# A change to a kernel

A Trainium2 kernel in Tile for eight cores. Each change is traced through the code before it is run; then its result is given, and at the end why.

## The inputs

From the reference program:

~~~python
kernel_name = 'mk_adj_preln_d4_adj_r2_2ba728'
~~~

The reference program's inputs, by name, type and shape, before any split over the cores:

~~~text
x: bfloat16 [4096, 128]
adj: bfloat16 [4096, 4096]
L0_gnn_W_in: bfloat16 [128, 128]
L0_gnn_W_out: bfloat16 [128, 128]
L1_gnn_W: bfloat16 [128, 128]
L1_gnn_b: bfloat16 [128]
L2_gnn_W: bfloat16 [128, 128]
L2_gnn_b: bfloat16 [128]
L3_gnn_W: bfloat16 [128, 128]
L3_gnn_b: bfloat16 [128]
~~~

## The kernel

This version passes the check below.

~~~python
from concourse import bass, mybir
from concourse.masks import make_identity
BF = mybir.dt.bfloat16
F32 = mybir.dt.float32
ACT = mybir.ActivationFunctionType
ALU = mybir.AluOpType
EPS = 1e-5
NC_ = 8
T = 4
def input_shard_spec():
    rows = ("core_a", "core_b", "hbm")
    return {"adj": (rows, None), "x": (rows, None)}
def kernel(tc, ins, outs):
    nc = tc.nc
    out = outs[0]
    groups = [list(range(NC_))]
    with (
        tc.sbuf_pool(name="sb", bufs=1) as sb,
        tc.sbuf_pool(name="wk", bufs=4) as wk,
        tc.psum_pool(name="ps", bufs=2) as ps,
        tc.psum_pool(name="pz", bufs=1) as pz,
        tc.tile_pool(name="dr", bufs=1, space=bass.MemoryType.DRAM) as dr,
        tc.manual_schedule(
            engines={
                mybir.EngineType.PE, mybir.EngineType.SP, mybir.EngineType.Pool,
                mybir.EngineType.DVE, mybir.EngineType.Activation,
            }
        ),
    ):
        tab = sb.tile([128, 1], F32, name="tab")
        nc.vector.memset(tab[:], 0.0)
        tab2 = sb.tile([128, 1], BF, name="tab2")
        nc.scalar.activation(tab[:], tab[:], ACT.Silu)
        x_bf = sb.tile([128, T, 128], BF, name="x_bf")
        nc.sync.dma_start(
            out=x_bf[:].rearrange("p (h s) f -> p h s f", h=2),
            in_=ins["x"][:, :].rearrange("(h p s) f -> p h s f", h=2, s=2),
        )
        w0 = sb.tile([128, 256], BF, name="w0")
        nc.scalar.dma_start(out=w0[:, 0:128], in_=ins["L0_gnn_W_in"][:, :])
        nc.scalar.dma_start(out=w0[:, 128:256], in_=ins["L0_gnn_W_out"][:, :])
        a = []
        for h in range(2):
            for cg in range(2):
                tiles = []
                for t in range(T):
                    t_ = sb.tile([128, 4, 256], BF, name=f"a{h}{cg}_{t}")
                    nc.sync.dma_start(
                        out=t_[:],
                        in_=ins["adj"][:, :].rearrange(
                            "(i p s) (c h j) -> i s h p c j", i=2, s=2, c=NC_, h=2
                        )[t // 2, t % 2, h, :, 4 * cg : 4 * cg + 4, :],
                    )
                    tiles.append(t_)
                a.append(tiles)
        warm = sb.tile([128, 512], BF, name="warm")
        nc.vector.memset(warm[:], 0.0)
        wps = pz.tile([128, 512], F32, name="wps", tag="z3")
        for k in range(6):
            nc.tensor.matmul(wps[:], warm[:, 0:128], warm[:], start=True, stop=True)
        idf = sb.tile([128, 128], F32, name="idf")
        make_identity(nc, idf[:])
        idb = sb.tile([128, 128], BF, name="idb")
        nc.vector.tensor_copy(idb[:], idf[:])
        e0 = sb.tile([128, 128], BF, name="e0")
        nc.vector.memset(e0[:], 0.0)
        nc.vector.memset(e0[0:1, :], 1.0)
        epsc = sb.tile([128, 1], F32, name="epsc")
        nc.vector.memset(epsc[:], EPS)
        mhalf = sb.tile([128, T], F32, name="mhalf")
        nc.vector.memset(mhalf[:], -0.5)
        xh = [sb.tile([128, 2, 128], F32, name=f"x{h}") for h in range(2)]
        xt = [xh[t // 2][:, t % 2, :] for t in range(T)]
        degp1_all = sb.tile([128, T], F32, name="degp1")
        degp1 = [degp1_all[:, t : t + 1] for t in range(T)]
        at_01 = [[sb.tile([128, 4, 128, 2], BF, name=f"at{g}_{t}") for t in range(2)] for g in range(4)]
        at_23 = [sb.tile([128, 4, 2, 128, 2], BF, name=f"at{g}_23") for g in range(4)]
        def at_pairs(g, t):
            return at_01[g][t][:] if t < 2 else at_23[g][:, :, t - 2]
        def at(c, jq, iq):
            return at_pairs(2 * (jq // 2) + c // 4, iq)[:, c % 4, :, jq % 2]
        SETS = [[(0, 3), (1, 0), (1, 1), (1, 2), (1, 3)], [(2, 0), (2, 2), (2, 3)]]
        BLK = SETS[0] + SETS[1]
        blk = [sb.tile([128, 4, len(u), 4, 32], F32, name=f"blk{k}") for k, u in enumerate(SETS)]
        stg = [sb.tile([128, 4, len(u), 4, 32], F32, name=f"stg{k}") for k, u in enumerate(SETS)]
        def place(g, t):
            return [(k, u.index((g, t))) for k, u in enumerate(SETS) if (g, t) in u][0]
        def pairs(g, t):
            return a[g][t][:].rearrange("p c j -> p (c j)").bitcast(F32)
        def block_transposes(g, t):
            k, n = place(g, t)
            nc.vector.transpose(blk[k][:, :, n], pairs(g, t).rearrange("p (c a s) -> p a c s", c=4, a=4))
        def block_move(engine, k, b, a_):
            o, i = (
                t_[k][32 * p : 32 * p + 32, q].rearrange("p u c r -> p (u c r)") for t_, p, q in ((stg, a_, b), (blk, b, a_))
            )
            if engine is nc.vector:
                o, i = o.bitcast(BF), i.bitcast(BF)
            engine.tensor_copy(out=o, in_=i)
        def block_order(g, t, copy):
            k, n = place(g, t)
            copy(at_pairs(g, t).rearrange("p c (b r) v -> p b c (r v)", b=4), stg[k][:, :, n].bitcast(BF))
        def at_piece(c, jq, h, q0, n):
            g = 2 * (jq // 2) + c // 4
            if h == 1:
                return [(slice(0, 2), at_23[g][:, c % 4, :, q0 : q0 + n, jq % 2])]
            return [(t, at_01[g][t][:, c % 4, q0 : q0 + n, jq % 2]) for t in range(2)]
        def rstd(var, n, name, dp1=None):
            ve = wk.tile([128, n], F32, name=name + "v")
            if dp1 is None:
                nc.vector.tensor_scalar(ve[:], var, EPS, None, ALU.add)
            else:
                nc.vector.scalar_tensor_tensor(ve[:], var, EPS, dp1, ALU.add, ALU.mult)
            rs = wk.tile([128, n], F32, name=name)
            nc.gpsimd.tensor_tensor(rs[:], ve[:], mhalf[:, 0:n], ALU.pow)
            return rs
        def layernorm(src, dst, dp1=None):
            st = wk.tile([128, 6], F32, name="st")
            nc.vector.bn_stats(st[:], src)
            mv = wk.tile([128, 2], F32, name="mv")
            nc.vector.bn_aggr(mv[:], st[:])
            rs = rstd(mv[:, 1:2], 1, "rs", dp1)
            tmp = wk.tile([128, 128], F32, name="lt")
            nc.vector.tensor_scalar(tmp[:], src, mv[:, 0:1], 0.0, ALU.subtract, ALU.max)
            nc.gpsimd.tensor_scalar(dst[:], tmp[:], rs[:], 1.0, ALU.mult, ALU.mult)
        def transposes(g, t, copy=True):
            a32 = pairs(g, t).rearrange("p (c q) -> p c q", c=4)
            tr = ps.tile([128, 4, 128], F32, name="tr", tag="tr")
            for c in range(4):
                nc.tensor.transpose(tr[:, c, :], a32[:, c, :], idf[:])
            late = lambda: nc.vector.tensor_copy(at_pairs(g, t).rearrange("p c i v -> p c (i v)").bitcast(F32), tr[:])
            return late() if copy else late
        gi = sb.tile([128, T, 130], BF, name="gi")
        go = [sb.tile([128, 2, 130], BF, name=f"go{k}") for k in range(2)]
        for t_ in [gi] + go:
            nc.vector.memset(t_[:, :, 128:130], 1.0)
        st0 = sb.tile([128, T, 6], F32, name="st0")
        mv0 = sb.tile([128, T, 2], F32, name="mv0")
        for k in range(T):
            nc.vector.bn_stats(st0[:, k, :], x_bf[:, k, :])
        for k in range(T):
            nc.vector.bn_aggr(mv0[:, k, :], st0[:, k, :])
        rs0 = rstd(mv0[:, :, 1], T, "rs0")
        h0 = sb.tile([128, T, 128], BF, name="h0")
        for k in range(T):
            nc.vector.tensor_scalar(h0[:, k, :], x_bf[:, k, :], mv0[:, k, 0:1], 0.0, ALU.subtract, ALU.max)
        transposes(0, 0)
        h0t_ps = [
            pz.tile([128, 2, 128], BF, name="h0t_ps0", tag="z0"), ps.tile([128, 2, 128], BF, name="h0t_ps1", tag="tr")
        ]
        h0t = [sb.tile([128, 2, 128], BF, name=f"h0t{k}") for k in range(2)]
        for k in range(2):
            for t in range(2):
                nc.tensor.transpose(h0t_ps[k][:, t, :], h0[:, 2 * k + t, :], idb[:])
            (nc.scalar.copy, nc.vector.tensor_copy)[k](h0t[k][:], h0t_ps[k][:])
        def times_w0(k, g_ps, lo):
            for t in range(2):
                nc.tensor.matmul(g_ps[:, t, :], h0t[k][:, t, :], w0[:, lo : lo + 128], start=True, stop=True)
        go_ps = [pz.tile([128, 2, 128], F32, name=f"go_ps{k}", tag=f"z{1 + k}") for k in range(2)]
        gi_ps = pz.tile([128, T, 128], F32, name="gi_ps", tag="z3")
        late = transposes(0, 1, copy=False)
        for k in range(2):
            times_w0(k, go_ps[k], 128)
        for t in range(2):
            nc.scalar.activation(go[0][:, t, 0:128], go_ps[0][:, t, :], ACT.Copy, scale=rs0[:, t : t + 1])
        nc.vector.tensor_tensor(
            go[1][:, :, 0:128], go_ps[1][:], rs0[:, 2:4].unsqueeze(2).broadcast_to([128, 2, 128]), ALU.mult
        )
        late()
        transposes(0, 2)
        for k in range(2):
            times_w0(k, gi_ps[:, 2 * k : 2 * k + 2, :], 0)
        for t in range(T):
            nc.gpsimd.tensor_copy(xt[t], x_bf[:, t, :])
        gall = sb.tile([128, NC_, T, 130], BF, name="gall")
        pmsg = [sb.tile([128, NC_, 2, 130], BF, name=f"pmsg{h}") for h in range(2)]
        pall = [sb.tile([128, NC_, 2, 130], BF, name=f"pall{h}") for h in range(2)]
        hall = [[sb.tile([128, NC_, 128], BF, name=f"h{l}_{t}") for t in range(T)] for l in range(4)]
        hown = [[sb.tile([128, 128], BF, name=f"o{l}_{t}") for t in range(T)] for l in range(4)]
        PIECES = ((0, 0, 64), (0, 64, 64), (1, 0, 64), (1, 64, 32), (1, 96, 32))
        fin = [
            t_[:].rearrange("p c t f -> p (c t f)")[:, 0 : NC_ * 256].rearrange("p (c s f) -> p c s f", c=NC_, s=2)
            for t_ in pall + [gall]
        ] + [sb.tile([128, NC_, 2, 128], BF, name=f"fin{k}")[:] for k in range(3, len(PIECES))]
        fpc = [sb.tile([128, 2, 128], BF, name=f"fpc{k}") for k in range(len(PIECES))]
        nc.gpsimd.memset(pmsg[1][:, :, :, 129:130], 0.0)
        shared = [gall[:], pall[0][:], pall[1][:]] + fin[3:] + [t_[:] for l in hall for t_ in l]
        with tc.collective(replica_groups=groups, shared_outs=shared, sems=24) as cc:
            sems = list(cc.sems)
            def gather(dst, src):
                s = sems.pop()
                inc = cc.remote_dma_broadcast_einops(dst, src, remote_sem=s, repeat="R p f -> S p R f")
                cc.wait_inc(s, inc, acquire=[dst])
            def exchange(dst, src):
                s = sems.pop()
                d, r = (t_[:].rearrange("p c a b -> p c (a b)") for t_ in (dst, src))
                inc = cc.remote_dma_broadcast_einops(d, r, remote_sem=s, rearrange="R P S F -> S P R F")
                cc.wait_inc(s, inc, acquire=[dst[:]])
            def partials(g, ks, tags, between=lambda t: None):
                h = g // 2
                pp = [(ps if tag[0] in "tp" else pz).tile([128, 2, 129], F32, name=f"p{tag}", tag=tag) for tag in tags]
                def mm(k, p, t, s):
                    a4 = a[g][t][:, k].rearrange("p (q s) -> p q s", s=2)
                    nc.tensor.matmul(
                        p[:, s, :], a4[:, :, s], go[t // 2][:, t % 2, 0:129], start=(t == 0), stop=(t == T - 1)
                    )
                for t in range(T):
                    between(t)
                    for k, p in zip(ks, pp):
                        mm(k, p, t, 0)
                for k, p in zip(ks, pp):
                    for t in range(T):
                        mm(k, p, t, 1)
                    nc.scalar.copy(pmsg[h][:, 4 * (g % 2) + k, :, 0:129], p[:])
            acc = []
            pending = []
            def tick():
                for p in list(pending):
                    p[0] -= 1
                    if p[0] <= 0:
                        pending.remove(p)
                        p[1]()
            def flush():
                while pending:
                    pending.sort(key=lambda p: p[0])
                    pending.pop(0)[1]()
            def start_steps(steps):
                for after, emit in steps:
                    if after == 0:
                        emit()
                    else:
                        pending.append([after, emit])
            def norm_steps(t0, iq, l, dis=True):
                st = wk.tile([128, 6], F32, name="st")
                mv = wk.tile([128, 2], F32, name="mv")
                ve = wk.tile([128, 1], F32, name="ve")
                rs = wk.tile([128, 1], F32, name="rs")
                tmp = wk.tile([128, 128], F32, name="lt")
                dst = hown[l][iq]
                def var_rstd():
                    if dis:
                        nc.vector.scalar_tensor_tensor(ve[:], mv[:, 1:2], EPS, degp1[iq], ALU.add, ALU.mult)
                    else:
                        nc.vector.tensor_scalar(ve[:], mv[:, 1:2], EPS, None, ALU.add)
                    nc.gpsimd.tensor_tensor(rs[:], ve[:], mhalf[:, 0:1], ALU.pow)
                def last():
                    nc.gpsimd.tensor_scalar(dst[:], tmp[:], rs[:], 1.0, ALU.mult, ALU.mult)
                    gather(hall[l][iq][:], dst[:])
                return [
                    (t0, lambda: nc.vector.bn_stats(st[:], xt[iq])),
                    (t0 + 5, lambda: nc.vector.bn_aggr(mv[:], st[:])),
                    (t0 + 8, var_rstd),
                    (t0 + 9, lambda: nc.vector.tensor_scalar(
                        tmp[:], xt[iq], mv[:, 0:1], 0.0, ALU.subtract, ALU.max)),
                    (t0 + 13, last),
                ]
            def a_gi(t, groups, first, last):
                n = 0
                for g in groups:
                    for c in range(4 * (g % 2), 4 * (g % 2) + 4):
                        for v in range(2):
                            jq = 2 * (g // 2) + v
                            nc.tensor.matmul(
                                acc[t][:], at(c, jq, t), gall[:, c, jq, 0:129],
                                start=(first and n == 0), stop=(last and n == 8 * len(groups) - 1),
                            )
                            n += 1
                            tick()
            def deg_step(dm, dg):
                return lambda: nc.vector.scalar_tensor_tensor(dm[:], dg[:], 0.0, dg[:], ALU.is_le, ALU.max)
            def col_sum(h):
                sps = ps.tile([128, 2, 130], F32, name="sps", tag="tr")
                for r in range(NC_):
                    nc.tensor.matmul(
                        sps[:].rearrange("p t f -> p (t f)"), idb[:], pall[h][:, r, :, :].rearrange("p t f -> p (t f)"),
                        start=(r == 0), stop=(r == NC_ - 1),
                    )
                    tick()
                    tick()
                return sps
            def col_ops(h, sps):
                dg = wk.tile([128, 2], F32, name="cdg")
                dm = wk.tile([128, 2], F32, name="cdm")
                def update(t):
                    k = t % 2
                    nc.vector.scalar_tensor_tensor(
                        xt[t], sps[:, k, 0:128], dm[:, k : k + 1], xt[t], ALU.mult, ALU.add
                    )
                return {
                    f"D{h}": lambda: nc.vector.tensor_reduce(
                        dg[:], pall[h][:, :, :, 128].rearrange("p c t -> p t c"), mybir.AxisListType.X, ALU.add),
                    f"M{h}": deg_step(dm, dg),
                    f"R{h}": lambda: nc.vector.reciprocal(dm[:], dm[:]),
                    f"u{2 * h}": lambda: update(2 * h),
                    f"u{2 * h + 1}": lambda: update(2 * h + 1),
                }
            def row_ops(t):
                dg = wk.tile([128, 1], F32, name="rdg")
                dm = wk.tile([128, 1], F32, name="rdm")
                norm = [step for _, step in norm_steps(0, t, 0, False)]
                return {
                    f"d{t}": lambda: nc.vector.tensor_copy(dg[:], acc[t][:, 128:129]),
                    f"m{t}": deg_step(dm, dg),
                    f"r{t}": lambda: nc.vector.reciprocal(dm[:], dm[:]),
                    f"x{t}": lambda: nc.vector.scalar_tensor_tensor(
                        xt[t], acc[t][:, 0:128], dm[:], xt[t], ALU.mult, ALU.add),
                    **{f"{c}{t}": step for c, step in zip("bavtg", norm)},
                    f"p{t}": lambda: nc.vector.tensor_scalar(degp1[t], dg[:], 1.0, None, ALU.add),
                }
            for t in range(T):
                nc.scalar.activation(gi[:, t, 0:128], gi_ps[:, t, :], ACT.Copy, scale=rs0[:, t : t + 1])
            for k in range(4):
                partials(0, [k], [("pp", "tr")[k % 2]])
            for u in SETS[0]:
                block_transposes(*u)
            nc.gpsimd.tensor_copy(tab2[:], a[2][0][:, 0, 0:1])
            gather(gall[:].rearrange("p c t f -> p c (t f)"), gi[:].rearrange("p t f -> p (t f)"))
            nc.gpsimd.memset(pmsg[0][:, :, :, 129:130], 0.0)
            partials(1, range(4), ["z0", "z1", "z2", "z3"])
            exchange(pall[0], pmsg[0])
            on_pool = [(0, b, b) for b in range(4)] + [(1, b, b) for b in range(4)]
            turns = [(b, a_) for b in range(4) for a_ in range(4) if a_ != b]
            on_pool[4:4] = [(0, *u) for u in turns[:6]]
            on_pool += [(1, *u) for u in turns[:2]]
            on_dve = [(0, *u) for u in turns[6:]] + [(1, *u) for u in turns[2:]]
            for u in on_pool[:10]:
                block_move(nc.gpsimd, *u)
            late = transposes(2, 1, copy=False)
            block_transposes(2, 0)
            late()
            block_transposes(2, 2)
            block_transposes(2, 3)
            for u in on_pool[10:]:
                block_move(nc.gpsimd, *u)
            for _ in range(2):
                block_move(nc.vector, *on_dve.pop(0))
            partials(2, range(4), ["z0", "z1", "z2", "z3"])
            def between(t):
                transposes(3, t)
                block_move(nc.vector, *on_dve.pop())
            partials(3, range(4), ["z0", "z1", "z2", "z3"], between)
            exchange(pall[1], pmsg[1])
            for u in on_dve:
                block_move(nc.vector, *u)
            acc += [pz.tile([128, 129], F32, name=f"acc{t}", tag=f"z{t}") for t in range(T)]
            def early(t):
                a_gi(t, [g for g in range(4) if (g, t) not in BLK], True, False)
            def rest(t):
                a_gi(t, [g for g in range(4) if (g, t) in BLK], False, True)
            for t in range(3):
                early(t)
            for g, t in sorted(BLK, key=lambda u: u[1]):
                block_order(g, t, nc.scalar.copy if (g, t) in ((1, 1), (1, 2), (1, 3), (0, 3)) else nc.vector.tensor_copy)
            w = []
            for l in (1, 2, 3):
                t_ = sb.tile([128, 128], BF, name=f"w{l}")
                nc.scalar.dma_start(out=t_[:], in_=ins[f"L{l}_gnn_W"][:, :])
                w.append(t_)
            brow = sb.tile([128, 3, 128], BF, name="brow")
            nc.gpsimd.memset(brow[:], 0.0)
            for k, l in enumerate((1, 2, 3)):
                nc.scalar.dma_start(out=brow[0:1, k, :], in_=ins[f"L{l}_gnn_b"][:].unsqueeze(0))
            bb = sb.tile([128, 128], BF, name="bb")
            nc.scalar.dma_start(out=bb[:], in_=ins["L1_gnn_b"][:].unsqueeze(0).broadcast_to([128, 128]))
            ops = col_ops(0, col_sum(0))
            rest(0)
            early(3)
            ops |= col_ops(1, col_sum(1))
            rest(1)
            rest(2)
            rest(3)
            for t in range(T):
                ops |= row_ops(t)
            order = "D0 D1 M0 M1 R0 R1 u0 u1 d0 m0 r0 x0 b0 a0 v0 t0 g0 u2 u3 d1 m1 r1 x1 b1 a1 v1 t1 g1 d2 m2 p0 r2 p1 x2 b2 d3 a2 m3 v2 r3 t2 g2 x3 b3 p2 a3 p3 v3 t3 g3"
            for name in order.split():
                ops[name]()
            def layer(l, blocks, own, finish):
                z, left = {}, {}
                for jq, iqs in blocks:
                    if callable(jq):
                        jq()
                        continue
                    for iq in iqs:
                        if iq not in z:
                            bank = iq % T
                            shape = [128, 128] if iq < T else [128, 2, PIECES[iq - T][2]]
                            z[iq] = pz.tile(shape, F32, name=f"z{l}{iq}", tag=f"z{bank}")
                            left[iq] = T
                        left[iq] -= 1
                    for c in range(NC_):
                        for iq in iqs:
                            first = left[iq] == T - 1 and c == 0
                            for n, (part, rhs) in enumerate(
                                [(slice(None), at(c, jq, iq))] if iq < T else at_piece(c, jq, *PIECES[iq - T])
                            ):
                                nc.tensor.matmul(
                                    z[iq][:, part], hall[l][jq][:, c, :], rhs, start=first and n == 0,
                                    stop=(left[iq] == 0 and c == NC_ - 1 and not own),
                                )
                            if iq < T or PIECES[iq - T][2] == 64 or c % 2:
                                tick()
                    for iq in iqs:
                        if left[iq] == 0:
                            if own and iq < T:
                                nc.tensor.matmul(z[iq][:], hown[l][iq][:], idb[:], start=False, stop=True)
                            elif own:
                                h, q0, n = PIECES[iq - T]
                                for k in range(2):
                                    nc.tensor.matmul(
                                        z[iq][:, k, :], hown[l][2 * h + k][:], idb[:, q0 : q0 + n],
                                        start=False, stop=(k == 1),
                                    )
                            start_steps(finish(iq, z[iq]))
            def tiles(iq, *names):
                return [wk.tile([128, 128], F32, name=n) for n in names]
            def norm_sqrt_steps(t0, iq, l, late):
                st = wk.tile([128, 6], F32, name="st")
                mv = wk.tile([128, 2], F32, name="mv")
                sq = wk.tile([128, 1], F32, name="sq")
                rs = wk.tile([128, 1], F32, name="rs")
                tmp = wk.tile([128, 128], F32, name="lt")
                dst = hown[l][iq]
                def root():
                    nc.scalar.activation(sq[:], mv[:, 1:2], ACT.Sqrt, bias=epsc[:], scale=1.0)
                    nc.vector.tensor_scalar(tmp[:], xt[iq], mv[:, 0:1], 0.0, ALU.subtract, ALU.max)
                def last():
                    nc.vector.tensor_scalar(dst[:], tmp[:], rs[:], dis[:, iq : iq + 1], ALU.mult, ALU.mult)
                    gather(hall[l][iq][:], dst[:])
                return [
                    (t0, lambda: nc.vector.bn_stats(st[:], xt[iq])),
                    (t0 + 4, lambda: nc.vector.bn_aggr(mv[:], st[:])),
                    (t0 + 6, root),
                    (t0 + 10 + late, lambda: nc.vector.reciprocal(rs[:], sq[:])),
                    (t0 + 12 + late, last),
                ]
            def w_steps(z, k, iq, bias=False, t0=8):
                zt = wk.tile([128, 128], BF, name="zt")
                zw = ps.tile([128, 128], F32, name="zw", tag=("tr", "pp")[iq % 2])
                def copy():
                    if k == 0:
                        nc.scalar.copy(zt[:], z[:])
                    else:
                        nc.vector.tensor_tensor(zt[:], z[:], dis_row[:, :, iq], ALU.mult)
                def add():
                    nc.tensor.matmul(zw[:], e0[:], brow[:, k, :], start=True, stop=False)
                def mm():
                    nc.tensor.matmul(zw[:], zt[:], w[k][:], start=not bias, stop=True)
                return zw, [(0, copy)] + [(2, add)] * bias + [(t0 - bias, mm)]
            def fin_1a(iq, z):
                zw, steps = w_steps(z, 0, iq)
                (zb,) = tiles(iq, "zb")
                def act():
                    nc.scalar.activation(hown[1][iq][:], zb[:], ACT.Silu)
                    gather(hall[1][iq][:], hown[1][iq][:])
                return steps + [
                    (9, lambda: nc.vector.tensor_tensor(zb[:], zw[:], bb[:], ALU.add)),
                    (13, act),
                ]
            def fin_1b(iq, z):
                zw, steps = w_steps(z, 0, iq, bias=True)
                (sl,) = tiles(iq, "sl")
                def act():
                    nc.scalar.activation(sl[:], zw[:], ACT.Silu)
                    if iq == T - 1:
                        nc.scalar.activation(tab[:], epsc[:], ACT.Sqrt)
                return steps + [
                    (9, act),
                    (13, lambda: nc.vector.tensor_tensor(xt[iq], xt[iq], sl[:], ALU.add)),
                ] + norm_steps(18, iq, 2)
            def fin_2(iq, z):
                t0, late = ((8, 0), (9, 4), (11, 1), (13, 0))[iq]
                zw, steps = w_steps(z, 1, iq, True, t0)
                return steps + [
                    (t0, lambda: nc.vector.scalar_tensor_tensor(xt[iq], zw[:], 0.0, xt[iq], ALU.max, ALU.add)),
                ] + norm_sqrt_steps(t0 + 4, iq, 3, late)
            out_v = out[:, :].rearrange("(c h q s) f -> h q c s f", c=NC_, h=2, s=2)
            def fin_3(iq, z):
                k = iq - T
                h, q0, n = PIECES[k]
                rows = slice(q0, q0 + n)
                zt = ztp[k]
                zw = ps.tile([128, 2, 128], F32, name="zwp", tag=("tr", "pp")[k % 2])
                fpc = sb.tile([128, 2, 128], BF, name=f"fpc{k}")
                def copy():
                    nc.vector.tensor_tensor(
                        zt[:, :, rows], z[:], dis_row[:, rows, 2 * h : 2 * h + 2].rearrange("p q v -> p v q"), ALU.mult
                    )
                def add():
                    b = brow[:, 2:3, :].broadcast_to([128, 2, 128])
                    nc.tensor.matmul(zw[:], e0[:], b, start=True, stop=False)
                def mm():
                    for v in range(2):
                        nc.tensor.matmul(zw[:, v, :], zt[:, v, :], w[2][:], start=False, stop=(v == 1))
                def send():
                    nc.vector.scalar_tensor_tensor(fpc[rows], zw[rows], 0.0, xh[h][rows], ALU.max, ALU.add)
                    gather(fin[k][rows].rearrange("p c s f -> p c (s f)"), fpc[rows].rearrange("p s f -> p (s f)"))
                    nc.sync.dma_start(out=out_v[h][rows], in_=fin[k][rows])
                t0 = 9 if k == 1 else 8
                return [(0, copy), (2, add), (t0, mm), (t0, send)]
            ALL = (0, 1, 2, 3)
            layer(
                0,
                [(0, (0, 1)), (0, (2,)), (0, (3,)), (1, (0, 1)), (1, (2, 3)), (2, (0, 1)), (3, (0,)), (3, (1,)),
                 (2, (2,)), (3, (2,)), (2, (3,)), (3, (3,))],
                False, fin_1a,
            )
            dis = sb.tile([128, T], F32, name="dis")
            nc.gpsimd.tensor_tensor(dis[:], degp1_all[:], mhalf[:], ALU.pow)
            dis_d = dr.tile([128, T], F32, name="dis_d")
            dis_row = sb.tile([128, 128, T], F32, name="dis_row")
            nc.sync.dma_start(out=dis_d[:], in_=dis[:])
            nc.sync.dma_start(
                out=dis_row[:].rearrange("p q t -> p (q t)"),
                in_=dis_d[:].rearrange("q t -> (q t)").unsqueeze(0).broadcast_to([128, 128 * T]),
            )
            ztp = [sb.tile([128, 2, 128], BF, name=f"ztp{k}") for k in range(len(PIECES))]
            def clear():
                for t_ in ztp:
                    nc.gpsimd.memset(t_[:], 0.0)
            layer(
                1,
                [(0, (0, 1)), (1, (0, 1)), (2, (0, 1)), (3, (0,)), (3, (1,))]
                + [(jq, (iq,)) for iq in (2, 3) for jq in ALL],
                False, fin_1b,
            )
            layer(
                2,
                [(0, (0, 1)), (1, (0, 1)), (0, (2, 3)), (2, (0, 1)), (clear, ()), (3, (0,)), (3, (1,)), (1, (2,)), (2, (2,)), (3, (2,)),
                 (1, (3,)), (2, (3,)), (3, (3,))],
                True, fin_2,
            )
            layer(
                3,
                [(0, (4, 5)), (1, (4, 5)), (0, (7,)), (2, (4, 5)), (1, (7,)), (0, (6,)), (3, (4,)), (3, (5,)), (1, (6,)), (2, (6,)),
                 (3, (6,)), (2, (7,)), (3, (7,))] + [(jq, (8,)) for jq in ALL],
                True, fin_3,
            )
            flush()
~~~

## The check

Each version is built for the chip and then run in the instruction-level simulator with its race detector on. The run must end, and the outputs must be finite and agree with the reference within bounds. A version can fail by a data race, a semaphore race, a deadlock, NaN or inf, wrong values, a read of memory that it has not written, or a refusal by the build. The simulator fills memory that was never written with NaN and refuses most reads of bytes that still belong to an earlier tile. Tile gives a tile its slot at its first write; tiles of one tag take their slots in the order in which the code first writes them, while other ready work may be reordered; a deadlock over slots is found when the kernel is built.

## Change 1, to the kernel above

~~~diff
--- before.py
+++ after.py
@@ -371,7 +371,7 @@
             rest(3)
             for t in range(T):
                 ops |= row_ops(t)
-            order = "D0 D1 M0 M1 R0 R1 u0 u1 d0 m0 r0 x0 b0 a0 v0 t0 g0 u2 u3 d1 m1 r1 x1 b1 a1 v1 t1 g1 d2 m2 p0 r2 p1 x2 b2 d3 a2 m3 v2 r3 t2 g2 x3 b3 p2 a3 p3 v3 t3 g3"
+            order = "D0 D1 M0 M1 R0 R1 u0 u1 d0 m0 r0 x0 b0 a0 v0 t0 g0 u2 d1 m1 u3 r1 x1 b1 d2 a1 m2 v1 r2 t1 g1 x2 p0 b2 p1 a2 d3 v2 m3 t2 g2 r3 p2 x3 b3 p3 a3 v3 t3 g3"
             for name in order.split():
                 ops[name]()
             def layer(l, blocks, own, finish):
@@ -468,7 +468,7 @@
                     (13, lambda: nc.vector.tensor_tensor(xt[iq], xt[iq], sl[:], ALU.add)),
                 ] + norm_steps(18, iq, 2)
             def fin_2(iq, z):
-                t0, late = ((8, 0), (9, 4), (11, 1), (13, 0))[iq]
+                t0, late = ((8, 0), (9, 4), (13, 1), (13, 0))[iq]
                 zw, steps = w_steps(z, 1, iq, True, t0)
                 return steps + [
                     (t0, lambda: nc.vector.scalar_tensor_tensor(xt[iq], zw[:], 0.0, xt[iq], ALU.max, ALU.add)),
@@ -495,7 +495,7 @@
                     nc.vector.scalar_tensor_tensor(fpc[rows], zw[rows], 0.0, xh[h][rows], ALU.max, ALU.add)
                     gather(fin[k][rows].rearrange("p c s f -> p c (s f)"), fpc[rows].rearrange("p s f -> p (s f)"))
                     nc.sync.dma_start(out=out_v[h][rows], in_=fin[k][rows])
-                t0 = 9 if k == 1 else 8
+                t0 = (8, 11, 9, 11, 0)[k]
                 return [(0, copy), (2, add), (t0, mm), (t0, send)]
             ALL = (0, 1, 2, 3)
             layer(
@@ -525,7 +525,7 @@
             )
             layer(
                 2,
-                [(0, (0, 1)), (1, (0, 1)), (0, (2, 3)), (2, (0, 1)), (clear, ()), (3, (0,)), (3, (1,)), (1, (2,)), (2, (2,)), (3, (2,)),
+                [(0, (0, 1)), (1, (0, 1)), (0, (2, 3)), (2, (0, 1)), (clear, ()), (1, (2,)), (3, (0,)), (3, (1,)), (2, (2,)), (3, (2,)),
                  (1, (3,)), (2, (3,)), (3, (3,))],
                 True, fin_2,
             )
~~~

### Trace

1. The diff, hunk by hunk.
- `order`: re-interleaves the row and column closures on DVE and Pool. It touches `xt`, `wk` tags `rdg`, `rdm`, `st`, `mv`, `ve`, `rs`, `lt`, and `degp1`.
- `fin_2`: the `t0` of `iq` 2 goes from 11 to 13.
- `fin_3`: `t0` becomes `(8, 11, 9, 11, 0)[k]`. It touches `zw` (tags `tr`/`pp`), `fpc` and the send.
- Layer 2 blocks: `(1, (2,))` moves ahead of `(3, (0,))`. It touches banks z0 to z2 and `hall[2]`.

2. Is a name in `order` lost or used too early? Column names D, M, R and u0 to u3 all occur once. Each row keeps d, m, r, x, b, a, v, t, g and p. Chain 2 reads `u2 ... d2 m2 r2 x2 b2 a2 v2 t2 g2`, and chain 3 has `u3` before `x3`. `p2` follows `d2`, and `p3` follows `d3`. First writes of `rdg` run d0, d1, d2, d3 and of `st` run b0 to b3, with `bufs=4`. `g0` to `g3` still pop semaphores in the same order. This closes.

3. Does the moved layer-2 block read `hall[2][1]` too early or miscount? `(1, (0, 1))` already reads that source two blocks before. Destination 2 gets sources 0, 1, 2, 3, so `left[2]` goes 4 to 0 at `(3, (2,))`. Its only start is at source 0, `first = left[iq] == T - 1 and c == 0`. The latest layer-1 norm step is at 18 + 13 = 31 ticks, while three 16-tick blocks precede `(2, (0, 1))` in layer 2. All of `hall[2]` is gathered before its reads.

4. Is `hall[3]` gathered before layer 3 reads it?
- `iq` 0: last step 8 + 4 + 12 = 24. The following `(3,(1,))`, `(2,(2,))`, `(3,(2,))` give 24 ticks.
- `iq` 1: 9 + 4 + 12 + 4 = 29. Four 8-tick blocks give 32.
- `iq` 2: 13 + 4 + 12 + 1 = 30. Layer 2 has 24 left, so the step falls 6 ticks into layer 3; source 2 is first read after 36 layer-3 ticks.
- `iq` 3: 13 + 4 + 12 = 29, and source 3 is read later still.

Every write is issued ahead of its read.

5. Are the `fin_3` steps still ordered? They are `[(0, copy), (2, add), (t0, mm), (t0, send)]`. For k = 0 to 3, `add` at 2 precedes `mm` at 8, 11, 9, 11, and `pending` keeps `mm` ahead of `send`. For k = 4 the list is `(0, copy), (2, add), (0, mm), (0, send)`. `start_steps` runs `if after == 0: emit()` at once and appends anything else. So copy, mm and send are issued immediately, while `add` waits for the final `flush()`.

6. What does that `mm` meet? `zw` of k = 4 is a new tile, tag `tr`. Its first write is now `matmul(zw[:, v, :], zt..., start=False, ...)`. The only `start=True` is in `add`, now issued after `send` has read `zw`. The Trainium skill's page on PSUM says a matmul without `first_mm` adds where the written bit is set and overwrites where clear. With two `tr` slots, already used by k = 0 and k = 2, the bits of all 256 columns are set. The accumulation therefore takes in an earlier tile's bytes.

7. Could the stale value be harmless numerically? Piece 4 sends partitions 96 to 127. The earlier `tr` tiles of k = 0 and 2 cover rows 0 to 63; `ztp` is zero elsewhere through `clear`, so their partitions 96 to 127 hold only `brow[:, 2]`, the bias. Adding onto that would reproduce the proper sum. Step 6 is thus not proof of wrong values: with bits and data carried over, the result is numerically right. If the bits were cleared, the bias would be missing.

8. The harmless value does not make the access owned. The new `zw` has no write before this accumulation, and the bytes belong to k = 0's or k = 2's tile. The stated check refuses most reads of an earlier tile's bytes; whether an accumulate counts as such a read is not shown by the printed lines. The late `add` overwrites a tile nobody reads afterwards.

9. Remaining items. `fin` 4 and its semaphore: 1 + 2 + 16 + 5 = 24 pops match `sems=24`. `z` of piece 8 reuses z0 after piece 4's copy, issued at step 0. Neither is disturbed.

10. Forecast: the order, layer and `fin_2` edits close. The one fault is that k = 4 accumulates on an unstarted tile, on every schedule. The likeliest first report is a read of an earlier tile's PSUM data. A pass is substantial, since those bytes equal the bias; wrong values come third.

Verdict before the run: it reads memory that it has not written, or goes out of bounds (chance of passing: 36 in 100).

### Result

The version read memory that it had not written, or went out of bounds.

~~~text
concourse.bass_interp.WorkerFailure: Worker process crashed during simulation: 1 (exit code 1), 2 (exit code 1), 3 (exit code 1), 4 (exit code 1), 5 (exit code 1), 6 (exit code 1), 7 (exit code 1), 8 (exit code 1)
Worker 1 raised RuntimeError: Attempt to read data for psum tensor zwp_1711 (id: 70) accessed memory that's potentially conflicting with
- zwp_1574 (line 482, id: 65)
(The other workers' errors are in this exception's `raised`, and on stderr.)
~~~

## Trying a fix

Steps 5, 6 and 8 found it: `zwp_1711` is likely k = 4's `zw`, accumulated by the `mm` emitted at `t0` 0, and `zwp_1574` likely k = 0's, the earlier `tr` tile. The last 0 must be at least `add`'s 2.

~~~diff
--- before.py
+++ after.py
@@ -496,5 +496,5 @@
                     gather(fin[k][rows].rearrange("p c s f -> p c (s f)"), fpc[rows].rearrange("p s f -> p (s f)"))
                     nc.sync.dma_start(out=out_v[h][rows], in_=fin[k][rows])
-                t0 = (8, 11, 9, 11, 0)[k]
+                t0 = (8, 11, 9, 11, 2)[k]
                 return [(0, copy), (2, add), (t0, mm), (t0, send)]
             ALL = (0, 1, 2, 3)
~~~

With 2 for k = 4, `add`, `mm` and `send` all go into `pending` at 2, and the stable sort in `flush()` keeps that order, so `start=True` comes first. k = 3's 11 steps run out within the 16 ticks of the piece 8 blocks, so nothing else is pending. Tile counts and the 24 semaphores stay. The remaining risk is a race from `order` or the moved layer-2 block that the crash hid; the recount finds none. Chance of passing: 90 in 100.

The patched version passed the check.

The pass confirms that `add` ahead of `mm` removes the refused read, and that no second fault in the other hunks stops the run; the patched version was not run on a chip. It cures the fault and adds no order beyond `add`, `mm`, `send`. Only the 0 for k = 4 is given up. `start_steps` could be mended instead, by raising each delay to at least that of the step before it in the list; only appending the zero-delay steps to `pending` would not do, since `flush()` sorts by count. No run tried this. No run tested a hunk alone.

## Why change 1 failed

The deciding rule is the check's: most reads of bytes that still belong to an earlier tile are refused. An accumulation into a reused slot, where the written bits are set, is such a read until a write of the new tile has covered those bytes; here that write is `add`'s matmul with `start=True`. Before the change k = 4 had `t0` 8, so `flush()`, which sorts by count, issued `add` at 2 first.

By the Trainium skill's page on PSUM, the bits left set would make a chip add, and by step 7's bias arithmetic the sum would come out right.

The trace in hindsight. The forecast was right, and by the real cause. Steps 5 and 6 decided it. One count in step 3 is off: `(1, (0, 1))` stands three matmul blocks before the moved `(1, (2,))`, not two, and nothing turns on it.

Step 8 left open whether an accumulate counts as a read of an earlier tile. The refusal, gone once `add` comes first, settles that it does. Step 7's arithmetic holds for partitions 96 to 127, but the run stopped before any values were compared. The arithmetic did not protect the access, so the weight it gave to a pass was too high.

The edits of steps 2 to 4 also stand in the patched version, which passes.

To carry over. When a delay in a list of deferred steps is lowered, to 0 or to any other value, check whether it falls below the delay of a step that must come first, such as the matmul carrying `start=True` for a reused PSUM tile. A stale value that happens to equal the right one does not make the access acceptable to the checker.
